# A change to a kernel

A Trainium2 kernel in raw Bass. Each change is traced through the code before it is run; then its result is given, and at the end why.

## The inputs

From the reference program:

~~~python
kernel_name = 'mk_adaln_ffn_d1_seqx_r2_1dd338'
~~~

The reference program's inputs, by name, type and shape:

~~~text
x: float32 [4, 1024, 512]
cond_512: float32 [4, 256]
L0_cond_W: float32 [1536, 512]
L0_cond_b: float32 [512]
L0_ffn_w1: float32 [2048, 512]
L0_ffn_b1: float32 [2048]
L0_ffn_w2: float32 [512, 2048]
L0_ffn_b2: float32 [512]
~~~

## The kernel

This version passes the check below.

~~~python
from contextlib import ExitStack
import concourse.bass as bass
from concourse import mybir
ALU = mybir.AluOpType
ACT = mybir.ActivationFunctionType
AX = mybir.AxisListType
F32 = mybir.dt.float32
F32R = mybir.dt.float32r
BF16 = mybir.dt.bfloat16
I32 = mybir.dt.int32
I16 = mybir.dt.int16
I8 = mybir.dt.int8
U8 = mybir.dt.uint8
P = 128
TB = 512
EPS = 1e-8
LOWEST = -3.0e38
INT_EDGE = 2.0 ** 31
BANKS = 8
CONDB_AT, B1_AT = 64, 128
def adaln_quantized_ffn(nc, x, cond, cond_w, cond_b, w1, b1, w2, b2, out):
    B, S, D = x.shape
    C = cond.shape[1]
    F = w1.shape[0]
    T = B * S
    NB = T // TB
    KD = D // P
    FT = F // P
    TJ = TB // P
    KC = 2 * KD
    CK = C // P
    Q = P // 4
    SLOTS = NB // 2
    FQ = FT // 4
    WC = 4 * D
    HB = FT * TB
    assert S == 2 * TB and D == TB and F == WC and NB == 2 * B == 2 * KD and NB % 4 == 0
    x_blocks = x.rearrange("b s d -> (b s) d").rearrange("(n p j) d -> n p (j d)", p=P, j=TJ)
    out_blocks = out.rearrange("b s d -> (b s) d").rearrange("(n p j) d -> n p (j d)", p=P, j=TJ)
    cw_rows = cond_w.rearrange("(k p) o -> p k o", p=P)
    w1_chunks = w1.rearrange("(c j p) d -> c p j d", p=P, j=4)
    w2_chunks = w2.rearrange("(c p) f -> c p f", p=P)
    spill = nc.dram_tensor("hidden_spill", [SLOTS, P, HB], F32, kind="Internal").ap()
    with ExitStack() as ctx:
        def sb(name, shape, dt=F32, stack=ctx):
            return stack.enter_context(nc.sbuf_tensor(name, shape, dt))
        def sem(name):
            return ctx.enter_context(nc.semaphore(name))
        ident = sb("ident", [P, P])
        ident_bf = sb("ident_bf", [P, P], BF16)
        ones_row = sb("ones_row", [1, P])
        fold = sb("fold", [P, B])
        condb_col = sb("condb_col", [P, KD])
        b1_col = sb("b1_col", [P, FT])
        xsum = sb("xsum", [P, NB * KD])
        raw_max = sb("raw_max", [P, NB * KD])
        bias1 = sb("bias1", [P, KD, B])
        bias1_inv = sb("bias1_inv", [P, KD, B])
        top1 = sb("top1", [P, B, KD])
        col = sb("col", [P, 1])
        peak = sb("peak", [1, 1])
        s_in = sb("s_in", [P, 1])
        s_in_inv = sb("s_in_inv", [P, 1])
        wmax = sb("wmax", [P, 2, 4])
        winv = sb("winv", [P, 2, 4])
        sw1 = sb("sw1", [P, FT])
        sw2 = sb("sw2", [P, KD])
        s1 = sb("s1", [P, FT])
        s1_inv = sb("s1_inv", [P, FT])
        qb1 = sb("qb1", [P, FT])
        qb1_t = sb("qb1_t", [P, FT])
        qb1_i = sb("qb1_i", [P, FT], I32)
        hmax = sb("hmax", [P, FT])
        htop = sb("htop", [P, FT])
        s_h = sb("s_h", [P, 1])
        s_h_inv = sb("s_h_inv", [P, 1])
        s_quant = sb("s_quant", [P, FT])
        s2_b = sb("s2_b", [P, D])
        b2_b = sb("b2_b", [P, D])
        steps = sb("steps", [P, 2, 4, TB], I16)
        w1_t = sb("w1_t", [P, KD, F], BF16)
        w2_t = sb("w2_t", [P, FT, D], BF16)
        pool_r = sb("pool_r", [P, NB * 1024])
        pool_q = sb("pool_q", [P, 2 * WC])
        with ExitStack() as first:
            x_in = sb("x_in", [P, 2, TJ, D], F32, first)
            x_hi = sb("x_hi", [P, 2, KD, TB], F32R, first)
            x_lo = sb("x_lo", [P, 2, KD, TB], F32R, first)
            cw_hi = sb("cw_hi", [P, KD, D], F32R, first)
            cw_lo = sb("cw_lo", [P, KD, D], F32R, first)
        hidden = sb("hidden", [P, SLOTS * HB])
        raw = hidden[:, 2 * HB:4 * HB]
        cw_in = pool_r[:, 0:KD * D].rearrange("p (k o) -> p k o", k=KD)
        cw_rest = pool_r[:, KD * D:3 * KD * D].rearrange("p (k o) -> p k o", k=KC)
        w_steps = pool_r[:, 3 * KD * D:3 * KD * D + WC // 4].bitcast(I8)
        w_bf = pool_r[:, 3 * KD * D + WC // 4:3 * KD * D + WC // 4 + WC // 2].bitcast(BF16)
        rows = pool_r[:, 15 * WC // 4:4 * WC]
        cond_rows = rows[0:B, 0:C].rearrange("b (k p) -> b k p", k=CK)
        condb_rows = rows[0:KD, C:C + P]
        b1_rows = rows[0:FT, C + P:C + 2 * P]
        bias_in = rows[:, 0:(KD + CK) * Q].rearrange("p (k q) -> p k q", q=Q)
        act_q = pool_r[:, :].bitcast(BF16)
        x_res = pool_r
        w_in = pool_q[:, :].rearrange("p (b c) -> p b c", b=2)
        hid_q = [w1_t[:, :, :].rearrange("p k f -> p (k f)").rearrange("p (f t) -> p f t", t=TB),
                 pool_q[:, :].bitcast(BF16).rearrange("p (f t) -> p f t", t=TB)]
        bias_parts = steps[:, 0, 0:2, :].bitcast(F32).rearrange("p a b -> p (a b)")
        b2_tmp = steps[:, 1, 0:2, :].bitcast(F32).rearrange("p a b -> p (a b)")
        steps_u8 = steps[:, :, :, :].bitcast(U8).rearrange("p a b t -> p (a b t)")
        bank = [ctx.enter_context(nc.psum_tensor(f"bank{i}", [P, 512], F32)) for i in range(BANKS)]
        XT = bank[0:4]
        REL = bank[4:6]
        WT = [bank[6][:, :].bitcast(BF16), bank[7][:, :].bitcast(BF16)]
        x0_landed = sem("x0_landed")
        x_landed = [sem("x_landed0"), sem("x_landed1")]
        cw_landed = [sem(f"cw_landed{k}") for k in range(KD)]
        rest_landed = sem("rest_landed")
        rows_landed = sem("rows_landed")
        b2_landed = sem("b2_landed")
        w_landed = [sem("w_landed0"), sem("w_landed1")]
        zeroed = sem("zeroed")
        ident_ready = sem("ident_ready")
        dve_step = sem("dve_step")
        cols_turned = sem("cols_turned")
        cw_hi_ready = sem("cw_hi_ready")
        cw_lo_ready = sem("cw_lo_ready")
        x_turned = sem("x_turned")
        hi_ready = sem("hi_ready")
        lo_ready = sem("lo_ready")
        rel_done = sem("rel_done")
        rel_taken = sem("rel_taken")
        winv_ready = sem("winv_ready")
        sw_ready = sem("sw_ready")
        w_steps_ready = sem("w_steps_ready")
        w_bf_ready = sem("w_bf_ready")
        w_turned = sem("w_turned")
        w_taken = sem("w_taken")
        mean_ready = sem("mean_ready")
        bias_done = sem("bias_done")
        parts_ready = sem("parts_ready")
        top_ready = sem("top_ready")
        top_turned = sem("top_turned")
        peak_ready = sem("peak_ready")
        peak_spread = sem("peak_spread")
        s_in_ready = sem("s_in_ready")
        act_steps_ready = sem("act_steps_ready")
        first_act_ready = sem("first_act_ready")
        act_q_ready = sem("act_q_ready")
        sw2_spread = sem("sw2_spread")
        sw2_copied = sem("sw2_copied")
        h_done = sem("h_done")
        h_taken = sem("h_taken")
        spilled = [sem("spilled0"), sem("spilled1")]
        reloaded = [sem("reloaded0"), sem("reloaded1")]
        xres_landed = [sem("xres_landed0"), sem("xres_landed1")]
        s_quant_ready = sem("s_quant_ready")
        steps_ready = sem("steps_ready")
        first_hid_ready = sem("first_hid_ready")
        hid_ready = sem("hid_ready")
        y_done = sem("y_done")
        y_taken = sem("y_taken")
        sums_ready = sem("sums_ready")
        stored = [sem("stored0"), sem("stored1")]
        last_pieces = [(j, bank[TJ + j], slice(0, D)) for j in range(TJ - 1)]
        last_pieces += [(TJ - 1, bank[BANKS - 1], slice(0, D // 2)), (TJ - 1, bank[0], slice(D // 2, D))]
        block = ctx.enter_context(nc.Block())
        @block.sync
        def _(sp):
            def load_x(n, par):
                sp.dma_start(x_in[:, par, :, :].rearrange("p j d -> p (j d)"),
                             x_blocks[bass.ds(n, 1), :, :].rearrange("a p c -> (a p) c")
                             ).then_inc(x_landed[par], 16)
            def load_w(chunks, n, par):
                dst = w_in[:, par, :]
                src = chunks[bass.ds(n, 1)]
                if chunks is w1_chunks:
                    dst = dst.rearrange("p (j d) -> p j d", j=4)
                    src = src.rearrange("a p j d -> (a p) j d")
                else:
                    src = src.rearrange("a p f -> (a p) f")
                sp.dma_start(dst, src).then_inc(w_landed[par], 16)
            def load_half(h, landed):
                half = slice(h * TJ // 2, (h + 1) * TJ // 2)
                sp.dma_start(x_in[:, 0, half, :].rearrange("p j d -> p (j d)"),
                             x_blocks[0, :, half.start * D:half.stop * D]).then_inc(landed, 16)
            def load_cw(chunks):
                for k in chunks:
                    sp.dma_start(cw_in[:, k, :], cw_rows[:, k, :]).then_inc(cw_landed[k], 16)
            load_half(0, x0_landed)
            load_cw(range(KD // 2))
            load_half(1, x_landed[0])
            sp.dma_start(cond_rows, cond.rearrange("b (k p) -> b k p", p=P)).then_inc(rows_landed, 16)
            sp.dma_start(condb_rows, cond_b.rearrange("(k p) -> k p", p=P)).then_inc(rows_landed, 16)
            sp.dma_start(b1_rows, b1.rearrange("(k p) -> k p", p=P)).then_inc(rows_landed, 16)
            load_cw(range(KD // 2, KD))
            load_x(1, 1)
            load_w(w1_chunks, 0, 0)
            load_w(w1_chunks, 1, 1)
            for par in range(2):
                sp.sem_inc(spilled[par], 16)
                sp.sem_inc(reloaded[par], 16)
            for n in range(2):
                sp.wait_ge(x_turned, KD * (n + 1))
                load_x(n + 2, n)
                sp.wait_ge(w_steps_ready, 4 * (n + 1))
                load_w(w1_chunks, n + 2, n)
            sp.dma_start(cw_rest, cw_rows[:, KD:3 * KD, :]).then_inc(rest_landed, 16)
            sp.dma_start(b2_b[:, :], b2.partition_broadcast(P)).then_inc(b2_landed, 16)
            with sp.Fori(1, 3) as it:
                for par in range(2):
                    n = 2 * it + par
                    sp.wait_ge(x_turned, KD * (n + 1))
                    load_x(n + 2, par)
                    sp.wait_ge(w_steps_ready, 4 * (n + 1))
                    load_w(w2_chunks, n - 2, par)
            with sp.Fori(0, SLOTS // 2) as it:
                for par in range(2):
                    n = 2 * it + par
                    sp.wait_ge(spilled[par], 16 + 16 * FQ * it)
                    for q in range(FQ):
                        sp.wait_ge(h_taken, BANKS + FT * n + 4 * (q + 1))
                        sp.dma_start(
                            spill[bass.ds(n, 1), :, q * 4 * TB:(q + 1) * 4 * TB].rearrange("a p c -> (a p) c"),
                            hidden[:, bass.ds(n * HB + q * 4 * TB, 4 * TB)]).then_inc(spilled[par], 16)
            for i in range(SLOTS):
                sp.wait_ge(h_done, FT * (2 * i + 2))
                sp.wait_ge(xres_landed[i % 2], 16 * (i // 2))
                sp.dma_start(x_res[:, i * WC:(i + 1) * WC], x_blocks[i + SLOTS]).then_inc(xres_landed[i % 2], 16)
            for par in range(2):
                sp.wait_ge(spilled[par], 16 + 16 * FQ * SLOTS // 2)
            def reload(n, it, par):
                sp.wait_ge(reloaded[par], 16 + 16 * FQ * it)
                for q in range(FQ):
                    sp.wait_ge(hid_ready, 2 + FQ * n + q + 1)
                    sp.dma_start(
                        hidden[:, bass.ds(n * HB + q * 4 * TB, 4 * TB)],
                        spill[bass.ds(n, 1), :, q * 4 * TB:(q + 1) * 4 * TB].rearrange("a p c -> (a p) c")
                    ).then_inc(reloaded[par], 16)
            def store(n, slot, blk, par):
                sp.wait_ge(y_taken, 2 + n + 1)
                sp.dma_start(out_blocks[bass.ds(blk, 1), :, :].rearrange("a p c -> (a p) c"),
                             x_res[:, bass.ds(slot * WC, WC)]).then_inc(stored[par], 16)
            with sp.Fori(0, SLOTS // 2) as it:
                for par in range(2):
                    reload(2 * it + par, it, par)
                for par in range(2):
                    n = 2 * it + par
                    store(n, n, n + SLOTS, par)
                    sp.wait_ge(stored[par], 16 * (it + 1))
                    sp.wait_ge(xres_landed[par], 16 * (SLOTS // 2 + it))
                    sp.dma_start(x_res[:, bass.ds(n * WC, WC)],
                                 x_blocks[bass.ds(n, 1), :, :].rearrange("a p c -> (a p) c")
                                 ).then_inc(xres_landed[par], 16)
            for n in range(SLOTS - 1):
                store(n + SLOTS, n, n, n % 2)
            n = SLOTS - 1
            for i, (j, _, cols) in enumerate(last_pieces):
                sp.wait_ge(y_taken, 2 + NB - 1 + i + 1)
                sp.dma_start(out_blocks[n, :, j * D + cols.start:j * D + cols.stop],
                             x_res[:, n * WC + j * D + cols.start:n * WC + j * D + cols.stop]
                             ).then_inc(stored[1], 16)
            sp.wait_ge(stored[0], 16 * SLOTS)
            sp.wait_ge(stored[1], 16 * (SLOTS - 1 + len(last_pieces)))
        @block.gpsimd
        def _(pool):
            pool.memset(ident[:, :], 0.0).then_inc(zeroed, 1)
            pool.memset(ident_bf[:, :], 0.0).then_inc(zeroed, 1)
            pool.wait_ge(zeroed, 2)
            for m in (ident, ident_bf):
                pool.affine_select(out=m[:, :], in_=m[:, :], compare_op=ALU.not_equal, fill=1.0, base=0,
                                   pattern=[[-1, P]], channel_multiplier=1).then_inc(ident_ready, 1)
        @block.tensor
        def _(pe):
            pe.sem_inc(w_turned, 1)
            pe.wait_ge(ident_ready, 2)
            def keep_warm(products, moving, free_bank):
                for _ in range(products):
                    pe.matmul(free_bank[:, 0:moving.shape[-1]], ident_bf[:, :], moving, start=True, stop=True)
            def turn_x(n, it, par):
                pe.wait_ge(x_landed[par], 16 * (it + 1))
                for k in range(KD):
                    pe.wait_ge(lo_ready, KD * (n - 1) + k + 1)
                    for j in range(TJ):
                        mm = pe.transpose(XT[k][:, j * P:(j + 1) * P], x_in[:, par, j, k * P:(k + 1) * P],
                                          ident[:, :])
                    mm.then_inc(x_turned, 1)
            def relation(n, par, ot):
                pe.wait_ge(rel_taken, KD * n + ot + 1)
                for k in range(KD):
                    if ot == 0:
                        pe.wait_ge(lo_ready, KD * n + k + 1)
                        pe.wait_ge(cw_lo_ready, k + 1)
                    for m, (w, v) in enumerate(((cw_hi, x_hi), (cw_hi, x_lo), (cw_lo, x_hi))):
                        mm = pe.matmul(REL[ot % 2][:, :], w[:, k, ot * P:(ot + 1) * P], v[:, par, k, :],
                                       start=(k == 0 and m == 0), stop=(k == KD - 1 and m == 2))
                mm.then_inc(rel_done, 1)
            def turn_w(n, half):
                if half == 0:
                    pe.wait_ge(w_bf_ready, 1 + n + 1)
                pe.wait_ge(w_taken, 1 + 2 * n + half)
                for t in range(8):
                    c = (8 * half + t) * P
                    mm = pe.transpose(WT[half][:, t * P:(t + 1) * P], w_bf[:, c:c + P], ident_bf[:, :])
                mm.then_inc(w_turned, 1)
            for h, landed in enumerate((x0_landed, x_landed[0])):
                keep_warm((20, 9)[h], ident_bf[:, :], REL[0])
                pe.wait_ge(landed, 16)
                for k in range(KD):
                    for j in range(h * TJ // 2, (h + 1) * TJ // 2):
                        mm = pe.transpose(XT[k][:, j * P:(j + 1) * P], x_in[:, 0, j, k * P:(k + 1) * P],
                                          ident[:, :])
                    if h == 1:
                        mm.then_inc(x_turned, 1)
            pe.wait_ge(rows_landed, 48)
            turned = bank[7]
            for k in range(CK):
                pe.transpose(turned[:, k * B:(k + 1) * B], cond_rows[:, k, :], ident[0:B, 0:B])
            pe.transpose(turned[:, CONDB_AT:CONDB_AT + KD], condb_rows, ident[0:KD, 0:KD])
            pe.transpose(turned[:, B1_AT:B1_AT + FT], b1_rows, ident[0:FT, 0:FT]).then_inc(cols_turned, 1)
            with pe.Fori(0, NB // 2 - 1) as it:
                for par in range(2):
                    n = 2 * it + par
                    relation(n, par, 0)
                    turn_x(n + 1, it + par, 1 - par)
                    for ot in range(1, KD):
                        relation(n, par, ot)
                    for half in range(2):
                        turn_w(n, half)
            n = NB - 2
            relation(n, 0, 0)
            turn_x(n + 1, NB // 2 - 1, 1)
            for ot in range(1, KD):
                relation(n, 0, ot)
            for half in range(2):
                turn_w(n, half)
            pe.wait_ge(mean_ready, 2)
            pe.wait_ge(lo_ready, KD * (NB - 1) + 1)
            pe.wait_ge(rest_landed, 16)
            for k in range(KC):
                v = bias_in[:, k if k < KD else KD + (k - KD) % CK, :]
                mm = pe.matmul(XT[0][(k % 4) * Q:(k % 4 + 1) * Q, :], v, cw_rest[:, k, :],
                               start=(k < 4), stop=(k >= KC - 4))
            mm.then_inc(bias_done, 1)
            n = NB - 1
            for ot in range(2):
                relation(n, 1, ot)
            pe.wait_ge(lo_ready, KD * NB)
            pe.wait_ge(parts_ready, 1)
            for k in range(KD):
                mm = pe.matmul(XT[3][:, k * B:(k + 1) * B], bias_parts[:, k * P:(k + 1) * P], fold[:, :],
                               start=True, stop=True)
            mm.then_inc(bias_done, 1)
            for ot in range(2, KD):
                relation(n, 1, ot)
            def spread_peak(count, moving, free_bank):
                pe.wait_ge(top_ready, count)
                pe.transpose(XT[0][0:1, 0:P], col[:, :], ident[:, :]).then_inc(top_turned, 1)
                keep_warm(2, moving, free_bank)
                pe.wait_ge(peak_ready, count)
                pe.matmul(XT[1][:, 0:1], ones_row[:, :], peak[:, :], start=True, stop=True
                          ).then_inc(peak_spread, 1)
            for half in range(2):
                turn_w(n, half)
            pe.wait_ge(rel_taken, 2 + NB * KD - 1)
            keep_warm(1, w1_t[:, 0, 0:TB], bank[4])
            spread_peak(1, w1_t[:, 0, 0:TB], bank[4])
            pe.wait_ge(sw_ready, NB)
            for k in range(KD):
                mm = pe.matmul(XT[2][:, k * P:(k + 1) * P], sw2[:, k:k + 1].to_broadcast([P, P]),
                               ident[:, :], start=True, stop=True)
            mm.then_inc(sw2_spread, 1)
            keep_warm(4, w1_t[:, 0, 0:TB], bank[4])
            pe.wait_ge(w_taken, 2 + 2 * NB)
            pe.wait_ge(sw2_copied, 1)
            def product1(n, ft):
                pe.wait_ge(h_taken, FT * n + ft + 1)
                for k in range(KD):
                    mm = pe.matmul(bank[ft % BANKS][:, :], w1_t[:, k, ft * P:(ft + 1) * P],
                                   act_q[:, bass.ds(n * (KD * TB) + k * TB, TB)],
                                   start=(k == 0), stop=(k == KD - 1))
                mm.then_inc(h_done, 1)
            pe.wait_ge(h_taken, BANKS)
            for k in range(KD):
                pe.wait_ge(first_act_ready, k + 1)
                for ft in range(BANKS):
                    mm = pe.matmul(bank[ft][:, :], w1_t[:, k, ft * P:(ft + 1) * P], act_q[:, k * TB:(k + 1) * TB],
                                   start=(k == 0), stop=(k == KD - 1))
                    if k == KD - 1:
                        mm.then_inc(h_done, 1)
            for ft in range(BANKS, FT):
                product1(0, ft)
            for blocks in ((1, SLOTS), (SLOTS, NB)):
                with pe.Fori(*blocks) as n:
                    pe.wait_ge(act_q_ready, 1 + n + 1)
                    for ft in range(FT):
                        product1(n, ft)
            pe.wait_ge(h_taken, FT * (NB - 1) + BANKS + 11)
            keep_warm(6, w2_t[:, 0, :], bank[2])
            spread_peak(2, w2_t[:, 0, :], bank[2])
            keep_warm(8, w2_t[:, 0, :], bank[2])
            pe.sem_inc(y_done, 1)
            def product2(n, par, tiles, first=False):
                for ft in range(FT):
                    if first and ft < 4:
                        pe.wait_ge(first_hid_ready, ft + 1)
                    elif ft % 4 == 0:
                        pe.wait_ge(hid_ready, 2 + FQ * n + ft // 4 + 1)
                    for j in tiles:
                        mm = pe.matmul(bank[TJ * par + j][:, :], hid_q[par][:, ft, j * P:(j + 1) * P],
                                       w2_t[:, ft, :], start=(ft == 0), stop=(ft == FT - 1))
                mm.then_inc(y_done, 1)
            for n in range(2):
                pe.wait_ge(y_taken, n + 1)
                product2(n, n, range(TJ), first=(n == 0))
            with pe.Fori(1, NB // 2 - 1) as it:
                for par in range(2):
                    pe.wait_ge(y_taken, 2 * it + par + 1)
                    product2(2 * it + par, par, range(TJ))
            pe.wait_ge(y_taken, NB - 2 + 1)
            product2(NB - 2, 0, range(TJ))
            pe.wait_ge(y_taken, NB - 1 + 1)
            for i, (j, y_bank, cols) in enumerate(last_pieces):
                if i == TJ:
                    pe.wait_ge(y_taken, NB + 1)
                for ft in range(FT):
                    if i == 0 and ft % 4 == 0:
                        pe.wait_ge(hid_ready, 2 + FQ * (NB - 1) + ft // 4 + 1)
                    mm = pe.matmul(y_bank[:, cols], hid_q[1][:, ft, j * P:(j + 1) * P], w2_t[:, ft, cols],
                                   start=(ft == 0), stop=(ft == FT - 1))
                mm.then_inc(y_done, 1)
        @block.scalar
        def _(act):
            def take_hi(n, par, chunks=range(KD)):
                for k in chunks:
                    act.wait_ge(x_turned, KD * n + k + 1)
                    act.activation(x_hi[:, par, k, :], XT[k][:, :], ACT.Copy,
                                   accum_out=xsum[:, bass.ds(n * KD + k, 1)]).then_inc(hi_ready, 1)
            def quantize_w(n, par, w2_rows):
                act.wait_ge(winv_ready, n + 1)
                act.wait_ge(w_bf_ready, 1 + n)
                for j in range(4):
                    s = 0 if w2_rows else j
                    act.activation(w_steps[:, j * D:(j + 1) * D], w_in[:, par, j * D:(j + 1) * D], ACT.Copy,
                                   scale=winv[:, par, s:s + 1]).then_inc(w_steps_ready, 1)
            def take_w1(n, half):
                act.wait_ge(w_turned, 1 + 2 * n + half + 1)
                for j in range(2):
                    ft = 4 * n + 2 * half + j
                    ins = act.activation(
                        w1_t[:, :, bass.ds(ft * P, P)],
                        WT[half][:, j * KD * P:(j + 1) * KD * P].rearrange("p (k f) -> p k f", k=KD), ACT.Copy)
                ins.then_inc(w_taken, 1)
            def take_w2(n, half):
                act.wait_ge(w_turned, 1 + 2 * n + half + 1)
                act.activation(w2_t[:, 8 * half:8 * half + 8, bass.ds((n - KD) * P, P)],
                               WT[half][:, :].rearrange("p (f d) -> p f d", f=8), ACT.Copy
                               ).then_inc(w_taken, 1)
            act.sem_inc(act_q_ready, 2)
            act.sem_inc(act_steps_ready, SLOTS + 1)
            def take_cw(k):
                act.wait_ge(cw_landed[k], 16)
                act.activation(cw_hi[:, k, :], cw_in[:, k, :], ACT.Copy).then_inc(cw_hi_ready, 1)
            for k in range(KD // 2):
                take_cw(k)
            take_hi(0, 0, range(KD // 2))
            for k in range(KD // 2, KD):
                take_cw(k)
                take_hi(0, 0, [k])
            with act.Fori(0, KD // 2) as it:
                for par in range(2):
                    n = 2 * it + par
                    take_hi(n + 1, 1 - par)
                    quantize_w(n, par, False)
                    for half in range(2):
                        take_w1(n, half)
            for n in range(KD, NB):
                if n + 1 < NB:
                    take_hi(n + 1, (n + 1) % 2)
                quantize_w(n, n % 2, True)
                for half in range(2):
                    take_w2(n, half)
            act.wait_ge(sw2_spread, 1)
            act.activation(s2_b[:, :], XT[2][:, :], ACT.Copy).then_inc(sw2_copied, 1)
            act.wait_ge(s_in_ready, 1)
            act_steps = steps_u8[:, 0:KD * TB]
            def quantize_act(n, b):
                act.wait_ge(act_q_ready, 1 + n)
                for k in range(KD):
                    ins = act.activation(act_steps[:, k * TB:(k + 1) * TB],
                                         raw[:, bass.ds((n * KD + k) * TB, TB)], ACT.Identity,
                                         scale=s_in_inv[:, 0:1], bias=bias1_inv[:, k, bass.ds(b, 1)])
                ins.then_inc(act_steps_ready, 1)
                act.wait_ge(act_steps_ready, SLOTS + 1 + n + 1)
                act.activation(act_q[:, bass.ds(n * (KD * TB), KD * TB)], act_steps, ACT.Copy
                               ).then_inc(act_q_ready, 1)
            quantize_act(1, 0)
            with act.Fori(1, B) as b:
                for par in range(2):
                    quantize_act(2 * b + par, b)
            def quantize_hidden(n, slot, q):
                act.wait_ge(hid_ready, FQ * n + q + 1)
                for f in range(4):
                    ft = 4 * q + f
                    ins = act.activation(steps[:, q % 2, f, :], hidden[:, bass.ds(slot * HB + ft * TB, TB)],
                                         ACT.Copy, scale=s_quant[:, ft:ft + 1])
                ins.then_inc(steps_ready, 1)
            act.wait_ge(s_quant_ready, 1)
            act.sem_inc(steps_ready, 1)
            for q in range(1, FQ):
                quantize_hidden(0, 0, q)
            for q in range(FQ):
                quantize_hidden(1, 1, q)
            with act.Fori(2, SLOTS) as slot:
                for q in range(FQ):
                    quantize_hidden(slot, slot, q)
            with act.Fori(0, SLOTS // 2) as it:
                for par in range(2):
                    slot = 2 * it + par
                    act.wait_ge(reloaded[par], 16 + 16 * FQ * (it + 1))
                    for q in range(FQ):
                        quantize_hidden(SLOTS + slot, slot, q)
        @block.vector
        def _(dve):
            done = [0]
            def step(ins):
                done[0] += 1
                ins.then_inc(dve_step, 1)
                dve.wait_ge(dve_step, done[0])
            def mark(ins):
                done[0] += 1
                ins.then_inc(dve_step, 1)
                return done[0]
            def take_lo(n, par, chunks=range(KD)):
                for k in chunks:
                    dve.wait_ge(hi_ready, KD * n + k + 1)
                    dve.tensor_tensor(x_lo[:, par, k, :], XT[k][:, :], x_hi[:, par, k, :].bitcast(F32),
                                      ALU.subtract).then_inc(lo_ready, 1)
            def take_relation(n, ot):
                dve.wait_ge(rel_done, KD * n + ot + 1)
                dve.tensor_scalar(raw[:, bass.ds((n * KD + ot) * TB, TB)], REL[ot % 2][:, :], 1.0, None,
                                  ALU.mult, ALU.max, accum_out=raw_max[:, bass.ds(n * KD + ot, 1)]
                                  ).then_inc(rel_taken, 1)
            def scale_w(n, it, par, w2_rows):
                base = done[0] + 2 * n
                cols = 1 if w2_rows else 4
                dve.wait_ge(w_landed[par], 16 * (it + 1))
                dve.tensor_reduce(wmax[:, par, 0:cols], w_in[:, par, :].rearrange("p (j d) -> p j d", j=cols),
                                  AX.X, ALU.max, apply_absolute_value=True).then_inc(dve_step, 1)
                dve.wait_ge(dve_step, base + 1)
                dve.tensor_scalar(wmax[:, par, 0:cols], wmax[:, par, 0:cols], EPS, 1.0 / 127.0, ALU.max, ALU.mult
                                  ).then_inc(dve_step, 1)
                dve.wait_ge(dve_step, base + 2)
                dve.tensor_copy(sw2[:, bass.ds(n - KD, 1)] if w2_rows else sw1[:, bass.ds(4 * n, 4)],
                                wmax[:, par, 0:cols]).then_inc(sw_ready, 1)
                dve.reciprocal(winv[:, par, 0:cols], wmax[:, par, 0:cols]).then_inc(winv_ready, 1)
            def cast_w(n):
                dve.wait_ge(w_steps_ready, 4 * (n + 1))
                dve.wait_ge(w_turned, 1 + 2 * n)
                dve.tensor_copy(w_bf, w_steps).then_inc(w_bf_ready, 1)
            step(dve.memset(ones_row[:, :], 1.0))
            step(dve.memset(hmax[:, :], LOWEST))
            step(dve.memset(raw_max[:, :], LOWEST))
            dve.sem_inc(rel_taken, 2)
            dve.sem_inc(w_bf_ready, 1)
            def take_cw_lo(k):
                dve.wait_ge(cw_landed[k], 16)
                dve.wait_ge(cw_hi_ready, k + 1)
                dve.tensor_tensor(cw_lo[:, k, :], cw_in[:, k, :], cw_hi[:, k, :].bitcast(F32), ALU.subtract
                                  ).then_inc(cw_lo_ready, 1)
            for k in range(KD // 2):
                take_cw_lo(k)
            take_lo(0, 0, range(KD // 2))
            for k in range(KD // 2, KD):
                take_cw_lo(k)
                take_lo(0, 0, [k])
            dve.wait_ge(ident_ready, 1)
            step(dve.tensor_reduce(fold[:, :], ident[:, :].rearrange("p (g q) -> p q g", q=Q)[:, 0:B, :],
                                   AX.X, ALU.add))
            dve.wait_ge(cols_turned, 1)
            step(dve.memset(rows[:, 0:(KD + CK) * Q], 0.0))
            step(dve.tensor_copy(bias_in[:, KD:KD + CK, 0:B],
                                 bank[7][:, 0:CK * B].rearrange("p (k b) -> p k b", k=CK)))
            step(dve.tensor_copy(condb_col[:, :], bank[7][:, CONDB_AT:CONDB_AT + KD]))
            dve.tensor_copy(b1_col[:, :], bank[7][:, B1_AT:B1_AT + FT]).then_inc(w_taken, 2)
            def phase1_block(n, it, par, w2_rows, last, means=False):
                if last:
                    scale_w(n, it, par, w2_rows)
                    dve.wait_ge(bias_done, 1)
                    dve.tensor_copy(bias_parts, XT[0][:, :]).then_inc(parts_ready, 1)
                    take_relation(n, 0)
                else:
                    take_relation(n, 0)
                    scale_w(n, it, par, w2_rows)
                    take_lo(n + 1, 1 - par, range(KD - 1))
                take_relation(n, 1)
                if not last:
                    take_lo(n + 1, 1 - par, [KD - 1])
                if last:
                    cast_w(n)
                    done[0] += 2 * NB
                    dve.wait_ge(bias_done, 2)
                    for k in range(KD):
                        ins = dve.tensor_scalar(bias1[:, k, :], XT[3][:, k * B:(k + 1) * B],
                                                condb_col[:, k:k + 1], None, ALU.add)
                    step(ins)
                take_relation(n, 2)
                if not last:
                    cast_w(n)
                if last:
                    dve.wait_ge(rel_taken, 2 + NB * KD - 1)
                    step(dve.tensor_tensor(top1[:, :, :], by_batch[:, 0], by_batch[:, 1], ALU.max))
                    step(dve.tensor_tensor(top1[:, :, :], top1[:, :, :],
                                           bias1[:, :, :].rearrange("p k b -> p b k"), ALU.add))
                    step(dve.tensor_reduce(col[:, :], top1[:, :, :], AX.XY, ALU.max))
                elif means:
                    halves = xsum[:, :].rearrange("p (b h k) -> p h k b", h=2, k=KD)
                    dve.wait_ge(hi_ready, NB * KD)
                    dve.tensor_tensor(bias_in[:, 0:KD, 0:B], halves[:, 0], halves[:, 1], ALU.add
                                      ).then_inc(mean_ready, 1)
                    dve.wait_ge(mean_ready, 1)
                    dve.tensor_scalar(bias_in[:, 0:KD, 0:B], bias_in[:, 0:KD, 0:B], 1.0 / S, None, ALU.mult
                                      ).then_inc(mean_ready, 1)
                take_relation(n, 3)
            by_batch = raw_max[:, :].rearrange("p (b h k) -> p h b k", h=2, k=KD)
            with dve.Fori(0, KD // 2) as it:
                for par in range(2):
                    phase1_block(2 * it + par, it, par, False, False)
            for n in range(KD, NB - 1):
                phase1_block(n, n // 2, n % 2, True, False, means=(n == NB - 2))
            phase1_block(NB - 1, NB // 2 - 1, 1, True, True)
            def scale_of(count, scale, inverse):
                dve.wait_ge(top_turned, count)
                row = XT[0][0:1, 0:P]
                dve.tensor_scalar(row, row, 1.0 / 255.0, EPS / 255.0, ALU.mult, ALU.max, accum_out=peak[:, :]
                                  ).then_inc(peak_ready, 1)
                dve.wait_ge(peak_spread, count)
                inverted = mark(dve.reciprocal(inverse[:, :], XT[1][:, 0:1]))
                copied = mark(dve.tensor_copy(scale[:, :], XT[1][:, 0:1]))
                return inverted, copied
            n = NB - 1
            dve.wait_ge(rel_taken, 2 + NB * KD)
            dve.tensor_scalar(col[:, :], raw_max[:, NB * KD - 1:NB * KD], bias1[:, KD - 1, B - 1:B], col[:, 0:1],
                              ALU.add, ALU.max).then_inc(top_ready, 1)
            _, copied = scale_of(1, s_in, s_in_inv)
            dve.wait_ge(dve_step, copied)
            dve.sem_inc(h_taken, BANKS)
            for k in range(KD):
                step(dve.tensor_scalar(steps[:, 1, k, :], raw[:, k * TB:(k + 1) * TB], bias1[:, k, 0:1],
                                       s_in_inv[:, 0:1], ALU.add, ALU.mult))
                dve.tensor_scalar(act_q[:, k * TB:(k + 1) * TB], steps[:, 1, k, :], 0.0, 255.0,
                                  ALU.max, ALU.min).then_inc(first_act_ready, 1)
                if k == 0:
                    dve.tensor_scalar(bias1_inv[:, :, :], bias1[:, :, :], s_in_inv[:, 0:1], None, ALU.mult
                                      ).then_inc(s_in_ready, 1)
            dve.sem_inc(act_steps_ready, 1)
            def rounded(value, as_int, kept):
                step(dve.tensor_copy(as_int, value))
                step(dve.tensor_scalar(kept, value, -INT_EDGE, INT_EDGE, ALU.max, ALU.min))
                step(dve.tensor_tensor(value, value, kept, ALU.subtract))
                step(dve.tensor_tensor(value, value, as_int, ALU.add))
            step(dve.tensor_scalar(s1[:, :], sw1[:, :], s_in[:, 0:1], None, ALU.mult))
            step(dve.reciprocal(s1_inv[:, :], s1[:, :]))
            step(dve.tensor_tensor(qb1[:, :], b1_col[:, :], s1_inv[:, :], ALU.mult))
            rounded(qb1[:, :], qb1_i[:, :], qb1_t[:, :])
            def take_h(n, slot, spill_wait):
                if spill_wait is None:
                    dve.wait_ge(act_steps_ready, 1 + SLOTS * slot)
                else:
                    dve.wait_ge(*spill_wait)
                dve.wait_ge(h_taken, BANKS + FT * n)
                for ft in range(FT):
                    dve.wait_ge(h_done, FT * n + ft + 1)
                    dve.tensor_scalar(hidden[:, bass.ds(slot * HB + ft * TB, TB)], bank[ft % BANKS][:, :],
                                      qb1[:, ft:ft + 1], hmax[:, ft:ft + 1], ALU.add, ALU.max,
                                      accum_out=hmax[:, ft:ft + 1]).then_inc(h_taken, 1)
            with dve.Fori(0, SLOTS) as slot:
                take_h(slot, slot, None)
            dve.wait_ge(b2_landed, 16)
            dve.wait_ge(sw2_copied, 1)
            step(dve.reciprocal(b2_tmp, s2_b[:, :]))
            step(dve.tensor_tensor(b2_b[:, :], b2_b[:, :], b2_tmp, ALU.mult))
            with dve.Fori(0, SLOTS // 2) as it:
                for par in range(2):
                    slot = 2 * it + par
                    take_h(SLOTS + slot, slot, (spilled[par], 16 + 16 * FQ * (it + 1)))
            dve.wait_ge(h_taken, BANKS + FT * NB)
            step(dve.tensor_tensor(htop[:, :], hmax[:, :], s1[:, :], ALU.mult))
            dve.tensor_reduce(col[:, :], htop[:, :], AX.X, ALU.max).then_inc(top_ready, 1)
            inverted, copied = scale_of(2, s_h, s_h_inv)
            dve.sem_inc(hid_ready, 2)
            dve.wait_ge(dve_step, inverted)
            dve.tensor_scalar(s_quant[:, :], s1[:, :], s_h_inv[:, 0:1], None, ALU.mult
                              ).then_inc(s_quant_ready, 1)
            dve.wait_ge(s_quant_ready, 1)
            def cast_hidden(n, q, par):
                dve.wait_ge(steps_ready, FQ * n + q + 1)
                if q == 0:
                    dve.wait_ge(y_done, n)
                dve.tensor_scalar(hid_q[par][:, 4 * q:4 * q + 4, :], steps[:, q % 2, :, :], 0.0, 255.0,
                                  ALU.max, ALU.min).then_inc(hid_ready, 1)
            last_x = (SLOTS - 1) * WC
            def finish_last():
                for i, (j, y_bank, cols) in enumerate(last_pieces):
                    y, xs = y_bank[:, cols], x_res[:, last_x + j * D + cols.start:last_x + j * D + cols.stop]
                    dve.wait_ge(y_done, NB - 1 + 2 + i)
                    step(dve.tensor_tensor(y, y, s2_b[:, cols], ALU.mult))
                    dve.tensor_tensor(xs, xs, y, ALU.add).then_inc(y_taken, 1)
            def finish(n, par, slot, landed, casts=()):
                xs = [x_res[:, bass.ds(slot * WC + j * D, D)] for j in range(TJ)]
                ys = [bank[TJ * par + j][:, :] for j in range(TJ)]
                dve.wait_ge(xres_landed[par], landed)
                for j in range(TJ):
                    dve.tensor_tensor(xs[j], xs[j], b2_b[:, :], ALU.add).then_inc(sums_ready, 1)
                dve.wait_ge(y_done, n + 2)
                for j in range(TJ):
                    dve.tensor_tensor(ys[j], ys[j], s2_b[:, :], ALU.mult).then_inc(sums_ready, 1)
                for q in casts:
                    cast_hidden(n + 2, q, par)
                for j in range(TJ):
                    dve.wait_ge(sums_ready, 2 * TJ * n + TJ + j + 1)
                    ins = dve.tensor_tensor(xs[j], xs[j], ys[j], ALU.add)
                ins.then_inc(y_taken, 1)
            dve.sem_inc(y_taken, 1)
            for f in range(4):
                step(dve.tensor_scalar(steps[:, 0, f, :], hidden[:, f * TB:(f + 1) * TB], s_quant[:, f:f + 1],
                                       None, ALU.mult))
                dve.tensor_scalar(hid_q[0][:, f, :], steps[:, 0, f, :], 0.0, 255.0, ALU.max, ALU.min
                                  ).then_inc(first_hid_ready, 1)
            dve.wait_ge(first_hid_ready, 4)
            dve.sem_inc(hid_ready, 1)
            dve.wait_ge(dve_step, copied)
            cast_hidden(0, 1, 0)
            step(dve.tensor_scalar(s2_b[:, :], s2_b[:, :], s_h[:, 0:1], None, ALU.mult))
            step(dve.tensor_scalar(b2_b[:, :], b2_b[:, :], s_h_inv[:, 0:1], None, ALU.mult))
            cast_hidden(0, 2, 0)
            rounded(b2_b[:, :], bank[4][:, :].bitcast(I32), bank[5][:, :])
            dve.sem_inc(y_taken, 1)
            cast_hidden(0, 3, 0)
            step(dve.tensor_tensor(b2_b[:, :], b2_b[:, :], s2_b[:, :], ALU.mult))
            with dve.Fori(0, SLOTS // 2) as it:
                for par in range(2):
                    n = 2 * it + par
                    for q in range(FQ):
                        cast_hidden(n + 1, q, 1 - par)
                    finish(n, par, n, 16 * (it + 1))
            for slot in range(SLOTS - 2):
                n = SLOTS + slot
                for q in range(FQ):
                    cast_hidden(n + 1, q, (n + 1) % 2)
                finish(n, n % 2, slot, 16 * (SLOTS // 2 + slot // 2 + 1), casts=(0, 1) if n == NB - 3 else ())
            dve.wait_ge(xres_landed[1], 16 * SLOTS)
            for j in range(TJ):
                xs = x_res[:, last_x + j * D:last_x + (j + 1) * D]
                x_summed = mark(dve.tensor_tensor(xs, xs, b2_b[:, :], ALU.add))
            dve.wait_ge(dve_step, x_summed)
            for q in range(2, FQ):
                cast_hidden(NB - 1, q, 1)
            finish(NB - 2, 0, SLOTS - 2, 16 * SLOTS)
            finish_last()
    return nc
_INS = ['x', 'cond_512', 'L0_cond_W', 'L0_cond_b', 'L0_ffn_w1', 'L0_ffn_b1', 'L0_ffn_w2', 'L0_ffn_b2']
def kernel(**inputs):
    import numpy as _np
    import concourse.bacc as _bacc
    from concourse import mybir as _mybir
    from concourse.bass_utils import run_bass_kernel_spmd as _run
    nc = _bacc.Bacc("TRN2", target_bir_lowering=False, num_devices=1, dynamic_dma_scratch_size=1024)
    arrays, args = {}, []
    for name in _INS:
        a = _np.ascontiguousarray(inputs[name])
        arrays[f"in_{name}_dram"] = a
        args.append(nc.dram_tensor(f"in_{name}_dram", a.shape, _mybir.dt.from_np(a.dtype), kind="ExternalInput").ap())
    shape = inputs['x'].shape
    args.append(nc.dram_tensor("out_dram", shape, _mybir.dt.float32, kind="ExternalOutput").ap())
    adaln_quantized_ffn(nc, *args)
    r = _run(nc, [arrays], core_ids=[0])
    return r.results[0]["out_dram"]
~~~

## The check

Each version is built for the chip and then run in the instruction-level simulator with its race detector on. The run must end, and the outputs must be finite and agree with the reference within bounds. A version can fail by a data race, a semaphore race, a deadlock, NaN or inf, wrong values, a read of memory that it has not written, or a refusal by the build. The simulator fills memory that was never written with NaN and refuses most reads of bytes that still belong to an earlier tile. The race detector takes semaphore waits and drains, with what follows from them, as order. Queue order serves between TensorE's matmuls and transposes, except in the row-tile case below; on another engine it does not order a compute instruction's write after an earlier compute instruction's read, whatever the distance. It also counts as data races, when nothing orders them, two engines on one PSUM bank and 32-partition quadrant, reads included; two matmuls from different row tiles of one tiling mode into one bank and quadrant; and two Pool instructions in which different Q7 cores both read or both write the same 16 partitions, the cores being counted from each operand's start partition. A wait on an engine's compute instruction covers its earlier compute instructions. Most reads of SBUF or PSUM bytes last written under another tensor's name are refused, padding included.

## Change 1, to the kernel above

~~~diff
--- before.py
+++ after.py
@@ -78,7 +78,7 @@
         s2_b = sb("s2_b", [P, D])
         b2_b = sb("b2_b", [P, D])
         steps = sb("steps", [P, 2, 4, TB], I16)
-        w1_t = sb("w1_t", [P, KD, F], BF16)
+        w1_t = sb("w1_t", [P, FT, KD, P], BF16)
         w2_t = sb("w2_t", [P, FT, D], BF16)
         pool_r = sb("pool_r", [P, NB * 1024])
         pool_q = sb("pool_q", [P, 2 * WC])
@@ -102,7 +102,7 @@
         act_q = pool_r[:, :].bitcast(BF16)
         x_res = pool_r
         w_in = pool_q[:, :].rearrange("p (b c) -> p b c", b=2)
-        hid_q = [w1_t[:, :, :].rearrange("p k f -> p (k f)").rearrange("p (f t) -> p f t", t=TB),
+        hid_q = [w1_t[:, :, :, :].rearrange("p f k q -> p f (k q)"),
                  pool_q[:, :].bitcast(BF16).rearrange("p (f t) -> p f t", t=TB)]
         bias_parts = steps[:, 0, 0:2, :].bitcast(F32).rearrange("p a b -> p (a b)")
         b2_tmp = steps[:, 1, 0:2, :].bitcast(F32).rearrange("p a b -> p (a b)")
@@ -110,7 +110,6 @@
         bank = [ctx.enter_context(nc.psum_tensor(f"bank{i}", [P, 512], F32)) for i in range(BANKS)]
         XT = bank[0:4]
         REL = bank[4:6]
-        WT = [bank[6][:, :].bitcast(BF16), bank[7][:, :].bitcast(BF16)]
         x0_landed = sem("x0_landed")
         x_landed = [sem("x_landed0"), sem("x_landed1")]
         cw_landed = [sem(f"cw_landed{k}") for k in range(KD)]
@@ -134,7 +133,7 @@
         w_steps_ready = sem("w_steps_ready")
         w_bf_ready = sem("w_bf_ready")
         w_turned = sem("w_turned")
-        w_taken = sem("w_taken")
+        cols_taken = sem("cols_taken")
         mean_ready = sem("mean_ready")
         bias_done = sem("bias_done")
         parts_ready = sem("parts_ready")
@@ -199,20 +198,29 @@
             for par in range(2):
                 sp.sem_inc(spilled[par], 16)
                 sp.sem_inc(reloaded[par], 16)
+            def turn_w(n):
+                sp.wait_ge(w_bf_ready, 1 + n + 1)
+                if n < KD:
+                    dst = w1_t[:, 4 * n:4 * n + 4, :, :].rearrange("p f k q -> p (f k) q")
+                else:
+                    dst = w2_t[:, :, (n - KD) * P:(n - KD + 1) * P]
+                sp.dma_start_transpose(dst, w_bf).then_inc(w_turned, 16)
             for n in range(2):
                 sp.wait_ge(x_turned, KD * (n + 1))
                 load_x(n + 2, n)
                 sp.wait_ge(w_steps_ready, 4 * (n + 1))
                 load_w(w1_chunks, n + 2, n)
-            sp.dma_start(cw_rest, cw_rows[:, KD:3 * KD, :]).then_inc(rest_landed, 16)
-            sp.dma_start(b2_b[:, :], b2.partition_broadcast(P)).then_inc(b2_landed, 16)
-            with sp.Fori(1, 3) as it:
-                for par in range(2):
-                    n = 2 * it + par
+                if n == 1:
+                    sp.dma_start(cw_rest, cw_rows[:, KD:3 * KD, :]).then_inc(rest_landed, 16)
+                    sp.dma_start(b2_b[:, :], b2.partition_broadcast(P)).then_inc(b2_landed, 16)
+                turn_w(n)
+            for n in range(2, NB):
+                if n + 2 < NB:
                     sp.wait_ge(x_turned, KD * (n + 1))
-                    load_x(n + 2, par)
+                    load_x(n + 2, n % 2)
                     sp.wait_ge(w_steps_ready, 4 * (n + 1))
-                    load_w(w2_chunks, n - 2, par)
+                    load_w(w2_chunks, n - 2, n % 2)
+                turn_w(n)
             with sp.Fori(0, SLOTS // 2) as it:
                 for par in range(2):
                     n = 2 * it + par
@@ -271,7 +279,6 @@
                                    pattern=[[-1, P]], channel_multiplier=1).then_inc(ident_ready, 1)
         @block.tensor
         def _(pe):
-            pe.sem_inc(w_turned, 1)
             pe.wait_ge(ident_ready, 2)
             def keep_warm(products, moving, free_bank):
                 for _ in range(products):
@@ -294,14 +301,6 @@
                         mm = pe.matmul(REL[ot % 2][:, :], w[:, k, ot * P:(ot + 1) * P], v[:, par, k, :],
                                        start=(k == 0 and m == 0), stop=(k == KD - 1 and m == 2))
                 mm.then_inc(rel_done, 1)
-            def turn_w(n, half):
-                if half == 0:
-                    pe.wait_ge(w_bf_ready, 1 + n + 1)
-                pe.wait_ge(w_taken, 1 + 2 * n + half)
-                for t in range(8):
-                    c = (8 * half + t) * P
-                    mm = pe.transpose(WT[half][:, t * P:(t + 1) * P], w_bf[:, c:c + P], ident_bf[:, :])
-                mm.then_inc(w_turned, 1)
             for h, landed in enumerate((x0_landed, x_landed[0])):
                 keep_warm((20, 9)[h], ident_bf[:, :], REL[0])
                 pe.wait_ge(landed, 16)
@@ -324,15 +323,11 @@
                     turn_x(n + 1, it + par, 1 - par)
                     for ot in range(1, KD):
                         relation(n, par, ot)
-                    for half in range(2):
-                        turn_w(n, half)
             n = NB - 2
             relation(n, 0, 0)
             turn_x(n + 1, NB // 2 - 1, 1)
             for ot in range(1, KD):
                 relation(n, 0, ot)
-            for half in range(2):
-                turn_w(n, half)
             pe.wait_ge(mean_ready, 2)
             pe.wait_ge(lo_ready, KD * (NB - 1) + 1)
             pe.wait_ge(rest_landed, 16)
@@ -359,23 +354,22 @@
                 pe.wait_ge(peak_ready, count)
                 pe.matmul(XT[1][:, 0:1], ones_row[:, :], peak[:, :], start=True, stop=True
                           ).then_inc(peak_spread, 1)
-            for half in range(2):
-                turn_w(n, half)
-            pe.wait_ge(rel_taken, 2 + NB * KD - 1)
-            keep_warm(1, w1_t[:, 0, 0:TB], bank[4])
-            spread_peak(1, w1_t[:, 0, 0:TB], bank[4])
+            warm_w1 = w1_t[:, 0, :, :].rearrange("p k q -> p (k q)")
+            pe.wait_ge(cols_taken, 1)
+            pe.wait_ge(w_turned, 16 * KD)
+            keep_warm(5, warm_w1, bank[6])
+            spread_peak(1, warm_w1, bank[6])
             pe.wait_ge(sw_ready, NB)
             for k in range(KD):
                 mm = pe.matmul(XT[2][:, k * P:(k + 1) * P], sw2[:, k:k + 1].to_broadcast([P, P]),
                                ident[:, :], start=True, stop=True)
             mm.then_inc(sw2_spread, 1)
-            keep_warm(4, w1_t[:, 0, 0:TB], bank[4])
-            pe.wait_ge(w_taken, 2 + 2 * NB)
+            keep_warm(4, warm_w1, bank[6])
             pe.wait_ge(sw2_copied, 1)
             def product1(n, ft):
                 pe.wait_ge(h_taken, FT * n + ft + 1)
                 for k in range(KD):
-                    mm = pe.matmul(bank[ft % BANKS][:, :], w1_t[:, k, ft * P:(ft + 1) * P],
+                    mm = pe.matmul(bank[ft % BANKS][:, :], w1_t[:, ft, k, :],
                                    act_q[:, bass.ds(n * (KD * TB) + k * TB, TB)],
                                    start=(k == 0), stop=(k == KD - 1))
                 mm.then_inc(h_done, 1)
@@ -383,7 +377,7 @@
             for k in range(KD):
                 pe.wait_ge(first_act_ready, k + 1)
                 for ft in range(BANKS):
-                    mm = pe.matmul(bank[ft][:, :], w1_t[:, k, ft * P:(ft + 1) * P], act_q[:, k * TB:(k + 1) * TB],
+                    mm = pe.matmul(bank[ft][:, :], w1_t[:, ft, k, :], act_q[:, k * TB:(k + 1) * TB],
                                    start=(k == 0), stop=(k == KD - 1))
                     if k == KD - 1:
                         mm.then_inc(h_done, 1)
@@ -395,6 +389,7 @@
                     for ft in range(FT):
                         product1(n, ft)
             pe.wait_ge(h_taken, FT * (NB - 1) + BANKS + 11)
+            pe.wait_ge(w_turned, 16 * NB)
             keep_warm(6, w2_t[:, 0, :], bank[2])
             spread_peak(2, w2_t[:, 0, :], bank[2])
             keep_warm(8, w2_t[:, 0, :], bank[2])
@@ -442,19 +437,6 @@
                     s = 0 if w2_rows else j
                     act.activation(w_steps[:, j * D:(j + 1) * D], w_in[:, par, j * D:(j + 1) * D], ACT.Copy,
                                    scale=winv[:, par, s:s + 1]).then_inc(w_steps_ready, 1)
-            def take_w1(n, half):
-                act.wait_ge(w_turned, 1 + 2 * n + half + 1)
-                for j in range(2):
-                    ft = 4 * n + 2 * half + j
-                    ins = act.activation(
-                        w1_t[:, :, bass.ds(ft * P, P)],
-                        WT[half][:, j * KD * P:(j + 1) * KD * P].rearrange("p (k f) -> p k f", k=KD), ACT.Copy)
-                ins.then_inc(w_taken, 1)
-            def take_w2(n, half):
-                act.wait_ge(w_turned, 1 + 2 * n + half + 1)
-                act.activation(w2_t[:, 8 * half:8 * half + 8, bass.ds((n - KD) * P, P)],
-                               WT[half][:, :].rearrange("p (f d) -> p f d", f=8), ACT.Copy
-                               ).then_inc(w_taken, 1)
             act.sem_inc(act_q_ready, 2)
             act.sem_inc(act_steps_ready, SLOTS + 1)
             def take_cw(k):
@@ -471,17 +453,14 @@
                     n = 2 * it + par
                     take_hi(n + 1, 1 - par)
                     quantize_w(n, par, False)
-                    for half in range(2):
-                        take_w1(n, half)
             for n in range(KD, NB):
                 if n + 1 < NB:
                     take_hi(n + 1, (n + 1) % 2)
                 quantize_w(n, n % 2, True)
-                for half in range(2):
-                    take_w2(n, half)
             act.wait_ge(sw2_spread, 1)
             act.activation(s2_b[:, :], XT[2][:, :], ACT.Copy).then_inc(sw2_copied, 1)
             act.wait_ge(s_in_ready, 1)
+            act.wait_ge(w_turned, 16 * NB)
             act_steps = steps_u8[:, 0:KD * TB]
             def quantize_act(n, b):
                 act.wait_ge(act_q_ready, 1 + n)
@@ -555,7 +534,7 @@
                 dve.reciprocal(winv[:, par, 0:cols], wmax[:, par, 0:cols]).then_inc(winv_ready, 1)
             def cast_w(n):
                 dve.wait_ge(w_steps_ready, 4 * (n + 1))
-                dve.wait_ge(w_turned, 1 + 2 * n)
+                dve.wait_ge(w_turned, 16 * n)
                 dve.tensor_copy(w_bf, w_steps).then_inc(w_bf_ready, 1)
             step(dve.memset(ones_row[:, :], 1.0))
             step(dve.memset(hmax[:, :], LOWEST))
@@ -581,7 +560,7 @@
             step(dve.tensor_copy(bias_in[:, KD:KD + CK, 0:B],
                                  bank[7][:, 0:CK * B].rearrange("p (k b) -> p k b", k=CK)))
             step(dve.tensor_copy(condb_col[:, :], bank[7][:, CONDB_AT:CONDB_AT + KD]))
-            dve.tensor_copy(b1_col[:, :], bank[7][:, B1_AT:B1_AT + FT]).then_inc(w_taken, 2)
+            dve.tensor_copy(b1_col[:, :], bank[7][:, B1_AT:B1_AT + FT]).then_inc(cols_taken, 1)
             def phase1_block(n, it, par, w2_rows, last, means=False):
                 if last:
                     scale_w(n, it, par, w2_rows)
~~~

### Trace

1. The diff, in order.
   - `w1_t` goes from `[P, KD, F]` to `[P, FT, KD, P]`. `hid_q[0]` becomes its `p f (k q)` view.
   - `WT`, the bf16 views of banks 6 and 7, goes away. `w_taken` is replaced by `cols_taken`.
   - SP gets `turn_w(n)`, a DMA transpose from `w_bf` that adds 16 to `w_turned`. The load loop is unrolled to Python ints, and `cw_rest` and `b2_b` load at n=1.
   - PE loses its transposes, its `sem_inc(w_turned, 1)` and its `w_taken` waits. Warming moves to bank 6, and waits on `cols_taken` and on `w_turned` at 64 and 128 appear. The `w1_t` indices change.
   - ACT loses `take_w1` and `take_w2` and waits for `w_turned` 128 before `quantize_act`.
   - DVE `cast_w` waits `16 * n`, and the `b1_col` copy increments `cols_taken`.

2. Shapes. TB=D=512, P=128, KD=4, F=2048, FT=16, NB=8, B=4, SLOTS=4. Old `w1_t` held 4·2048 bf16 and new holds 16·4·128, so both are 16 KiB per partition and space is unchanged. The view `p f (k q)` is `[128, 16, 512]`, contiguous, the same bytes and indexing as the old `(f t)` view.

3. Do the transposed values land where the matmuls read? For n<4, `w_bf` column c is j·512 + k·128 + p, because `w1_chunks` is `c p j d`. Block t = c//128 = 4j+k. The destination `w1_t[:, 4n:4n+4]` as `(f k) q` has f=4n+j, so block t maps to (f=4n+j, k) and entry [p, t, q] is `w_bf[q, t·128+p]`. `product1` reads `w1_t[:, ft, k, :]`, whose contraction partition is d inside chunk k. That agrees. For n=4..7, `w_bf` column is ft·128+p and the destination is `w2_t[:, ft, (n-4)·128 + q]`. Last trip n=7: columns 384..511. `product2` reads `w2_t[:, ft, :]`. This also agrees.

4. Is the transpose legal? The Trainium skill's page on DMA asks for an HWDGE engine, SBUF destination, 2-byte dtype, partitions in multiples of 16 and 32-byte alignment. SP is HWDGE, both sides are bf16, and there are 128 partitions. Slice offsets are multiples of 256 bytes, and `w_bf` starts 6656·4 bytes into `pool_r`. Base addresses follow small tensors such as `col` of 4 bytes, so alignment rests on the allocator's padding, which the printed lines do not show. All transposes sit on one queue, so the warning about two transposing streams does not apply, and plain DMAs alongside are allowed. There are no remote writes.

5. Can two transposes share `w_turned` in flight? `turn_w(n)` waits `w_bf_ready` n+2, which `cast_w(n)` posts after waiting `w_turned` 16n. n=0: wait 0, cast, ready=2, DMA to 16. n=1: wait 16, cast, ready=3, DMA to 32. n=7: wait 112, cast, ready=9, DMA to 128. Only one is in flight at a time, so partial counts cannot mix. The same wait protects `w_bf` from being overwritten while the DMA reads it.

6. Can SP now deadlock, since a turn stands between loads? At n=0, `load_x(2)` and `load_w(2)` issue, then `w_bf_ready` 2 is needed. `cast_w(0)` needs `take_lo(1)` and relations 0..2 of block 0, and x1 was loaded up front. At n=1, `x_turned` 8 comes in PE block 0, and `w_steps_ready` 8 needs `w_bf_ready` 2 and `take_hi(2)`, whose x2 is already issued. `turn_w(1)` then needs `cast_w(1)`, whose `w_turned` 16 comes from the earlier turn. At n=2, `x_turned` 12 comes in PE block 1. `load_x(4)` issues before `turn_w(2)`, while `cast_w(2)` needs only x3. At n=5, x7 and w2 chunk 3 are issued before `turn_w(5)`. For n=6 and 7 only turns remain. `cast_w(7)` follows `take_relation(7,1)`, which PE can produce without turns 6 and 7. No cycle appears.

7. Do loads overwrite live data? `load_x(n+2)` still waits for `x_turned` 4(n+1), and `load_w` for `w_steps_ready` 4(n+1). The latter follows DVE's read through `winv_ready`. `cw_rest` fills words 2048..6143 of `pool_r`, outside `cw_in`, `w_steps`, `w_bf` and `rows`. PE still waits `rest_landed`.

8. Banks after the removal. Bank 7 is written by the early transposes and read by DVE up to the `b1_col` copy. PE waits `cols_taken` 1 before going further, and products write bank 7 only after that and after `h_taken` 8. Bank 6 is touched only by PE warming until the products, and TensorE order serves there. The removed `rel_taken` 33 wait guarded bank 4 for warming, but warming is now elsewhere. Does anything else need it? XT[0] is written after `top_ready`, which DVE posts after `rel_taken` 34 and after its `bias_parts` copy. XT[1] follows `peak_ready`. XT[2] follows the `lo_ready` 32 wait, and its ACT read is covered by `sw2_copied`. Bank 4 receives products only after `h_taken` 8, which DVE posts after every relation is taken.

9. Who writes `w1_t` and `w2_t` before their first reads? PE waits `w_turned` 64, which is turns 0..3 complete, before `warm_w1` and all products. It waits 128 before `w2_t[:, 0, :]`, so turns 4..7 are complete. Neither wait can be satisfied by a later turn's partial count, by step 5. DVE later writes `hid_q[0]` over `w1_t` after all `h_done`, which follow PE's wait and its reads.

10. `w_bf` is reused as `act_q`. `w_bf` spans words 6656..7679, inside act blocks 6 and 7. DVE writes only block 0, words 0..1023, away from the DMA's source. ACT writes blocks 1..7 after `w_turned` 128, so the last transpose has finished reading. `x_res` loads reach those words with i=3 after `h_done` 128, which follows from `act_q_ready`, hence from the same ACT wait.

11. Did ACT's removed waits order anything else? `take_hi` depends on `x_turned`, and PE rewrites XT only after `lo_ready`. `quantize_w(n)` rewrites `w_steps` after `w_bf_ready` 1+n, so DVE's cast is complete. `x_hi[1-par]` is overwritten after `x_turned` for n+1, which follows relation(n-1) on PE. `s2_b` and `act_steps` keep their waits, `sw2_spread` and `s_in_ready`.

12. Weighing. No certain fault appears on any schedule. The riskiest new access is the transpose's read of `w_bf` against later writes. It is closed by `dve.wait_ge(w_turned, 16 * n)` and by ACT's `act.wait_ge(w_turned, 16 * NB)`. What remains is whether the builder accepts the three-dimensional transpose destination and its alignment, which nothing printed contradicts. The forecast is a pass.

Verdict before the run: it passes the check (chance of passing: 82 in 100).

### Result

The version passed the check. It also gave the right result on a Trainium2 chip.

## Why change 1 passed

A near version failed with a data race:

~~~text
RaceCondition: Single-core race (core 0)
WRITE(pool_r) without proper synchronization with prior op READ(pool_r) that updates w_turned to 128, but this WRITE only waited on w_turned >= 112. The prior op is SDMA packets on HWDGE queue of SP (qSPDynamicHW) engines 0,1,2,3,4,5,6,7,8,9,10,11,12,13,14,15 (#33 on engine 0).
Prior Instruction I-109 :  SP DmaTransposeAnt wait:S[w_bf_ready]>=9 out=[dt.bfloat16@w2_t_set+384:[[8192, 128], [512, 16], [1, 128]]] in=[dt.bfloat16@pool_r_set+13312:[[16384, 128], [1, 2048]]] tile_src_rows=16 tile_src_cols=128  update:S[w_turned]+=16
[cut]
~~~

From that version to this one:

~~~diff
--- before.py
+++ after.py
@@ -461,4 +461,5 @@
             act.activation(s2_b[:, :], XT[2][:, :], ACT.Copy).then_inc(sw2_copied, 1)
             act.wait_ge(s_in_ready, 1)
+            act.wait_ge(w_turned, 16 * NB)
             act_steps = steps_u8[:, 0:KD * TB]
             def quantize_act(n, b):
~~~

The fragile place is the last transpose. `turn_w(7)` is a DMA that reads `w_bf`, words 6656 to 7679 of `pool_r`, and `act_q` reuses those words: `quantize_act(6, 3)` and `quantize_act(7, 3)` write words 6144 to 8191.

Before the change, `take_w2(7, 1)` made ACT wait for `w_turned` 17 before quantizing, so PE's last read of `w_bf` was finished. Those waits went away with the evacuation. DVE's `dve.wait_ge(w_turned, 16 * n)` reaches only 112 at n=7, and ACT inherits that much through `s_in_ready`. PE's own wait for 128 comes after all of `product1`, too late for these writes.

The line `act.wait_ge(w_turned, 16 * NB)` supplies 128. Without it the near version failed: I-109 waits for `w_bf_ready` 9, reads from bf16 element 13312 (word 6656), and takes `w_turned` to 128, while the write had waited only for 112. The writer is cut from the message; it is likely ACT's cast in `quantize_act(6, 3)`.

The deciding rule is the check's: a compute instruction's write must be ordered after an SP DMA's earlier read of the same bytes by a wait. The Trainium skill's page on DMA agrees that only the full completion count shows a DMA done. Every earlier `w_bf` reuse is covered by `cast_w`.

The trace in hindsight. Step 10 decided it: it found the overlap of `w_bf` with act blocks 6 and 7 and closed it with ACT's wait for 128. Step 5 gave the other half, one transpose in flight and `cast_w(7)` waiting only for 112. Step 4 left base alignment to unseen allocator padding, and step 12 left the builder's acceptance of the three-dimensional destination open. The pass settles acceptance by the build, and the right result on the chip settles both for this layout. The destination printed for I-109, offset 384 with `[512, 16], [1, 128]`, agrees with step 3.

To carry over. When an on-engine transpose is replaced by a DMA and its evacuation code removed, list every later writer of the DMA's source bytes under any alias, and check that each waits for the last transfer's full count, since the loop's own wait stops one transfer short.
